# A change to a kernel

A Trainium2 kernel in raw Bass. Each change is traced through the code before it is run; then its result is given, and at the end why.

## The inputs

From the reference program:

~~~python
kernel_name = 'mk_gnn_preln_d2_gnn_r8_7c408c'
~~~

The reference program's inputs, by name, type and shape:

~~~text
x: float32 [6250, 256]
src: int32 [200000]
dst: int32 [200000]
edge_attr_64: float32 [200000, 64]
edge_type_16: int32 [200000]
edge_weight1: float32 [200000, 1]
L0_gnn_Wq: float32 [256, 256]
L0_gnn_Wk: float32 [256, 256]
L0_gnn_Wv: float32 [256, 256]
L0_gnn_W1: float32 [64, 256]
L0_gnn_b1: float32 [256]
L0_gnn_W2: float32 [256, 8]
L0_gnn_b2: float32 [8]
L0_gnn_Wo: float32 [256, 256]
L0_gnn_bo: float32 [256]
L1_gnn_weight: float32 [16, 256, 256]
L1_gnn_gate_weight: float32 [16, 256, 1]
~~~

## The kernel

This version passes the check below. Parts that the changes do not touch are left out, as marked.

~~~python
from contextlib import ExitStack
import concourse.bass as bass
from concourse import mybir
F32 = mybir.dt.float32
BF16 = mybir.dt.bfloat16
I32 = mybir.dt.int32
ALU = mybir.AluOpType
ACT = mybir.ActivationFunctionType
AX = mybir.AxisListType
P = 128
N, E, D, H, FE, RELS = 6250, 200000, 256, 8, 64, 16
HD = D // H
HD1 = HD + 1
BLOCKS = -(-N // P)
NPAD = BLOCKS * P
LAST_ROWS = N - (BLOCKS - 1) * P
GE = 2 * P
GROUPS = 16 * BLOCKS
FULL_GROUPS = E // GE
TAIL = E - FULL_GROUPS * GE
EPAD = GROUPS * GE
U = 4
STEPS = GROUPS + BLOCKS - 1
ITERS = STEPS // U
CHUNKS = GROUPS // U
TSTEPS = STEPS + U
TCOLS = 2 * TSTEPS
GCOLS = 2 * GROUPS
PADNODE = NPAD - 1
BIG = 1.0e30
EPS = 1.0e-5
Q32 = P // U
R = 8
CH = STEPS // R
KV = D + H * HD1
PENS = 770
LINE = 44
LINES = 160
WIN = 16 * (2 + 1 + 2 + U)
assert STEPS % (2 * R) == 0 and GROUPS % U == 0 and GROUPS * GE >= E and PADNODE >= N
def wait(eng, sem, value):
    if isinstance(value, int) and value <= 0:
        return
    eng.wait_ge(sem, value)
def hold(eng, sem, value, passed):
    eng.wait_ge(sem, value)
    eng.sem_inc(passed, 1)
def build(nc, x, src, dst, edge_attr, edge_type, edge_weight, wq, wk, wv, w1, b1, w2, b2, wo, bo,
          rel_w, gate_w, out):
    kv_d = nc.dram_tensor("kv_d", [NPAD, KV], F32, kind="Internal").ap()
    dstrow_d = nc.dram_tensor("dstrow_d", [TSTEPS, 2 * P], BF16, kind="Internal").ap()
    pens_d = nc.dram_tensor("pens_d", [TSTEPS, PENS], BF16, kind="Internal").ap()
    line_d = nc.dram_tensor("line_d", [1, CH, LINES], F32, kind="Internal").ap()
    src_d = nc.dram_tensor("src_d", [P, TCOLS], I32, kind="Internal").ap()
# ... lines 55 to 61 stand in the diff
            return ctx.enter_context(nc.sbuf_tensor(name, shape, dt))
        t = {}
        t["dst"] = sb("t_dst", [P, TCOLS])
        t["steps"] = sb("t_steps", [P, TSTEPS], I32)
        t["block"] = t["steps"][0:1, :]
        t["groups"] = t["steps"][32:33, :]
        t["gbase"] = t["steps"][64:65, 0:CH]
        t["iota"] = sb("t_iota", [P, P])
        t["node"] = sb("t_node", [P, 1])
        t["ident"] = sb("t_ident", [P, P])
        t["eps"] = sb("t_eps", [P, 1])
        t["one"] = sb("t_one", [P, 1])
        edge_tables(nc, t, src, dst, edge_type, edge_weight, dstrow_d, pens_d, line_d, src_d, rel_d, norm_d, past_d)
        with ExitStack() as att_ctx:
            att = att_ctx.enter_context(nc.sbuf_tensor("att", [P, BLOCKS, H, HD1], F32, side="right"))
            with nc.sbuf_tensor("q", [P, BLOCKS, D], F32) as q:
                node_projections(nc, t, q, att, x, wq, wk, wv, kv_d)
                attend(nc, t, q, att, edge_attr, w1, b1, w2, b2, kv_d, mlp_d, dstrow_d, pens_d, line_d, src_d)
            with nc.sbuf_tensor("x1", [P, BLOCKS, D], F32) as x1:
                messages(nc, t, att, x1, x, wo, bo, rel_w, gate_w, msg_d)
                att_ctx.close()
                message_sums(nc, t, x1, msg_d, rel_d, norm_d, past_d, out)
def phase(nc):
    ctx = ExitStack()
    sems = []
    def clear():
        nc.clear_and_free_semaphores(sems)
        nc.all_engine_barrier()
    ctx.callback(clear)
    def sb(name, shape, dt=F32):
        return ctx.enter_context(nc.sbuf_tensor(name, shape, dt))
    def ps(name, shape, dt=F32):
        return ctx.enter_context(nc.psum_tensor(name, shape, dt))
    def sem(name, n=None):
        if n is None:
            sems.append(nc.alloc_semaphore(name))
            return sems[-1]
        return [sem(f"{name}{i}") for i in range(n)]
    return ctx, sb, ps, sem
def edge_tables(nc, t, src, dst, edge_type, edge_weight, dstrow_d, pens_d, line_d, src_d, rel_d, norm_d, past_d):
    ctx, sb, ps, sem = phase(nc)
    J = -(-GROUPS // P)
    FULL_J = FULL_GROUPS // P
    REST = FULL_GROUPS - FULL_J * P
    PADROWS = GROUPS - FULL_J * P
    with ctx:
# ... lines 108 to 146 left out
        turned = [ps(f"turned{i}", [P, 512]) for i in range(4)]
        count = [ps(f"count{i}", [P, 512]) for i in range(2)]
        joint = [ps(f"joint{i}", [P, 512]) for i in range(2)]
# ... lines 150 to 185 left out
        def _(sp):
# ... lines 187 to 203 left out
            with nc.allow_non_contiguous_dma(reason="784 numbers"):
                sp.dma_start(past_d[:, 0:FULL_J * P].rearrange("a (j p) -> (a p) j", p=P), past[:, 0:FULL_J]).then_inc(stored, 16)
                sp.dma_start(past_d[:, FULL_J * P:GROUPS].rearrange("a p -> p a"), past[0:PADROWS, FULL_J:FULL_J + 1]).then_inc(stored, 16)
# ... lines 207 to 234 left out
        def _(pe):
# ... lines 236 to 246 left out
            for n, (f, to, half, k) in enumerate(jobs):
                if n >= 4:
                    pe.wait_ge(turned_taken if n >= 8 else dst_taken, n - 7 if n >= 8 else n - 3)
                if n < STEP_JOBS:
                    for i, (j, a, b) in enumerate(spans(half, BLOCKS - 1)):
                        rows = P if j < FULL_J else PADROWS
                        last = nc.tensor.matmul(turned[n % 4][:, a - half * HS:b - half * HS], f[0:rows, j, k::2], pick[0:rows, j, a:b],
                                                start=(i == 0), stop=(b == half * HS + HS), skip_group_check=True)
# ... lines 255 to 262 left out
            def on_line(to, half, column, shift, first, last):
                parts = [(j, max(a, j * P + shift), b) for j, a, b in spans(half, BLOCKS - 1 + shift) if max(a, j * P + shift) < b]
                for i, (j, a, b) in enumerate(parts):
                    rows = P if j < FULL_J else PADROWS
                    done = nc.tensor.matmul(to[0:1, a - half * HS:b - half * HS], column[0:rows, j:j + 1], pick[0:rows, j, a - shift:b - shift],
                                            start=(first and i == 0), stop=(last and i == len(parts) - 1), skip_group_check=True)
# ... lines 269 to 284 left out
        def _(act):
            for n, (f, to, half, k) in enumerate(jobs):
# ... lines 287 to 289 left out
                a, b = (half * HS, half * HS + HS) if n < STEP_JOBS else (half * HG, min(half * HG + HG, GROUPS))
# ... lines 291 to 300 left out
        def _(dve):
# ... lines 302 to 333 left out
            for half in range(2):
# ... lines 335 to 339 left out
                nc.vector.tensor_scalar(t["gbase"][:, c0:c1], count[half][64:65, R * c0 - a:HS:R][:, 0:c1 - c0], float(GROUPS - R), None, ALU.min)
# ... lines 341 to 370 left out
            nc.vector.tensor_scalar(base[:, :, :], step_of(grpf, 0)[:, :, 0:1], float(GROUPS - R), None, ALU.min)
# ... lines 372 to 384 left out
def blocks_loop(eng, body, last=BLOCKS):
# ... lines 386 to 392 left out
def node_projections(nc, t, q, att, x, wq, wk, wv, kv_d):
    ctx, sb, ps, sem = phase(nc)
# ... lines 395 to 401 left out
    with ctx:
# ... lines 403 to 411 left out
        turned = [ps(f"xT{i}", [P, 512]) for i in range(2)]
        qq = [ps(f"qq{i}", [P, 512]) for i in range(3)]
        kv = [ps(f"kv{i}", [P, 512]) for i in range(3)]
# ... lines 415 to 436 left out
        def _(sp):
            def load(i):
# ... lines 439 to 441 left out
                rows = x[bass.ds(i * (B * P), full * P), :].rearrange("(j p) d -> p j d", p=P)
# ... lines 443 to 450 left out
            def stores(i):
                for j in range(B):
                    n = B * i + j
                    sp.wait_ge(kv_ready, n + 1)
                    sp.dma_start(kv_d[bass.ds(n * P, P), :], kvo[:, j, :]).then_inc(kv_stored[j], 16)
# ... lines 456 to 471 left out
        def _(dve):
# ... lines 473 to 490 left out
            def iteration(i, more):
                for j in range(B):
                    if more:
# ... lines 494 to 497 left out
                        elif j == 2:
# ... lines 499 to 501 left out
                        elif j == 3:
                            aggregate(i + 1, (3, 4, 5, 6))
                        elif j == 5:
# ... lines 505 to 507 left out
                        elif j == 6:
# ... lines 509 to 522 left out
        def _(act):
            def root(i):
                act.wait_ge(mv_ready, B * (i + 1))
                nc.scalar.activation(std[:, :, :], mv[:, :, 1:2], ACT.Sqrt, bias=t["eps"][:, 0:1]).then_inc(std_ready, 1)
            def take_turned(n, j):
                act.wait_ge(turned_ready, n + 1)
                wait(act, proj_ready, n + 1 - BACK[j])
                nc.scalar.activation(hT[:, SLOT[j], :, :], turned[TURN[j]][:, 0:2 * P].rearrange("p (c n) -> p c n", c=2),
                                     ACT.Relu).then_inc(hT_ready, 1)
            def iteration(i, more):
                for j in range(B):
# ... lines 534 to 540 left out
                    nc.scalar.activation(q[:, bass.ds(n, 1), :].rearrange("p a d -> p (a d)"), qq[s][:, 0:D], ACT.Copy,
# ... lines 542 to 551 left out
        @block.tensor
        def _(pe):
            def turn(n, j):
                pe.wait_ge(xn_ready, n + 1)
                wait(pe, hT_ready, n + 1 - TURN_BACK[j])
                for c in range(2):
                    last = nc.tensor.transpose(turned[TURN[j]][:, c * P:(c + 1) * P], xn[:, j, c * P:(c + 1) * P], t["ident"][:, :])
                last.then_inc(turned_ready, 1)
            def iteration(i, more):
                for j in range(B):
                    n = B * i + j
                    s = SLOT[j]
                    if j < B - 1 or more:
                        turn(n + 1, (j + 1) % B)
                    pe.wait_ge(hT_ready, n + 1)
                    wait(pe, kv_ready, n + 1 - BACK[j])
                    for c in range(2):
                        nc.tensor.matmul(qq[s][:, 0:D], hT[:, s, c, :], w[:, c, 0:D], start=(c == 0), stop=(c == 1))
                    for c in range(2):
                        last = nc.tensor.matmul(kv[s][:, :], hT[:, s, c, :], w[:, c, D:3 * D], start=(c == 0), stop=(c == 1))
                    last.then_inc(proj_ready, 1)
            pe.wait_ge(w_in, 48)
            turn(0, 0)
            batches(pe, iteration)
IN_RANGE = "counted on the chip: s - BLOCKS < group(s) <= s and below GROUPS, block(s) = s - group(s)"
def block_of(nc, eng, t, s):
    return nc.values_load(t["block"][0:1, bass.ds(s, 1)], engines=(eng.engine,), min_val=0, max_val=BLOCKS - 1,
                          skip_runtime_bounds_check_because=IN_RANGE)
IN_RANGE = "counted on the chip: s - BLOCKS < group(s) <= s and below GROUPS, block(s) = s - group(s)"
def block_of(nc, eng, t, s):
    return nc.values_load(t["block"][:, bass.ds(s, 1)], engines=(eng.engine,), min_val=0, max_val=BLOCKS - 1,
                          skip_runtime_bounds_check_because=IN_RANGE)
SLOTS = 2 * R
LATE = R + 3
PICKS = 4
HOTS2 = 2
PASSES = STEPS // SLOTS
def attend(nc, t, q, att, edge_attr, w1, b1, w2, b2, kv_d, mlp_d, dstrow_d, pens_d, line_d, src_d):
    ctx, sb, ps, sem = phase(nc)
    RH = R * H
    with ctx:
        w1s = sb("w1s", [P, D])
        w2s = sb("w2s", [P, 2, Q32])
        b1s = sb("b1s", [P, 2])
# ... lines 596 to 603 stand in the diff
        far_dst = sb("far_dst", [P, 2, P])
        onehot = sb("onehot", [P, HOTS2, 2, P])
        idx = sb("idx", [P, 2, 2 * R], I32)
# ... lines 607 to 613 stand in the diff
        less_head = sb("less_head", [RH, R, H])
        place = sb("place", [RH, R, H])
        firstmax = sb("firstmax", [1, H, R])
        fwd = sb("fwd", [RH, GE])
        top = sb("top", [RH, GE])
        lastmax = sb("lastmax", [1, H, R + 1])
        carried = sb("carried", [1, H, R + 1])
        onward = sb("onward", [1, H, R])
        before = sb("before", [1, RH])
        after = sb("after", [1, RH])
        newmax = sb("newmax", [1, H])
        fall = sb("fall", [1, H])
        first_node = sb("first_node", [1, P])
        ends = sb("ends", [RH, 2])
        wgt = sb("wgt", [P, 2, 2, R, H])
        scale = sb("scale", [P, H])
        p_hid = [ps(f"p_hid{i}", [P, 512]) for i in range(2)]
        p_mlp = ps("p_mlp", [P, 512])
        p_q = [ps(f"p_q{i}", [P, 512]) for i in range(2)]
        sums = [ps(f"sums{i}", [P, 512]) for i in range(2)]
        p_soft = ps("p_soft", [P, 512])
        p_score = p_soft[0:RH, 0:GE]
        p_back = p_soft[:, GE:GE + 2 * RH]
        p_line = p_soft[0:1, GE + 2 * RH:GE + 4 * RH]
        p_ends = p_soft[0:RH, GE + 2 * RH:GE + 2 * RH + 2]
        p_scale = p_soft[:, GE + 2 * RH + H:GE + 2 * RH + 2 * H]
        w_in = sem("w1_in")
        w2_cleared = sem("w2_cleared")
        cleared = sem("at_cleared")
# ... lines 643 to 650 stand in the diff
        dsts_in = sem("dsts_in", 2)
        idx_in = sem("kv_idx_in", 2)
        emlp_in = sem("emlp_in")
        pens_in = sem("pens_in")
        line_in = sem("line_in")
        shift_in = sem("shift_in")
        place_ready = sem("place_ready")
        gathered = sem("kv_in", SLOTS)
        far_ready = sem("far_ready")
        pick_ready = sem("pickT_ready")
        fard_ready = sem("fard_ready")
        hot_ready = sem("hot_ready")
        q_done = sem("q_done")
        prod_done = sem("prod_done")
        dots_done = sem("dots_done")
        score_done = sem("score_done")
        fwd_done = sem("fwd_done")
        top_done = sem("top_done")
        line_up = sem("line_up")
        link = sem("line_link")
        line_done = sem("line_done")
        line_down = sem("line_down")
        ends_link = sem("ends_link")
        drop_done = sem("drop_done")
        drop_turned = sem("drop_turned")
        scale_ready = sem("scale_ready")
        wgt_ready = sem("wgt_ready")
        weighed = sem("weighed")
        summed = sem("summed")
        added = sem("added")
        scaled = sem("scaled")
        pool_go = sem("at_pool_go")
        dve_go = sem("at_dve_go")
        pe_go = sem("at_pe_go")
        block = ctx.enter_context(nc.Block())
        acc = att[:, :, :, :].rearrange("p b h c -> p b (h c)")
        chunks = edge_attr[0:FULL_GROUPS * GE, :].rearrange("(g p k) f -> p g (k f)", p=P, k=2)
        def first(i):
            return isinstance(i, int) and i == 0
        def passes(eng, body):
            body(0)
            with eng.Fori(1, CHUNKS // 4 - 2) as i:
                body(i)
            for i in range(CHUNKS // 4 - 2, PASSES + 1):
                body(i)
        def is_step(s):
            return not isinstance(s, int) or 0 <= s < STEPS
        def is_chunk(c):
            return not isinstance(c, int) or 0 <= c < CH
        def is_quad(m):
            return not isinstance(m, int) or 0 <= m < CHUNKS
        @block.sync
        def _(sp):
            def load_dsts(i, pair):
                if not first(i):
                    sp.wait_ge(pick_ready, U * i + 2 * pair + 2 - U)
                two = dstrow_d[bass.ds(U * i + 2 * pair, 2), :].rearrange("(a s) e -> a (s e)", a=1)
                sp.dma_start(dsts[:, 2 * pair:2 * pair + 2, :].rearrange("p s e -> p (s e)"),
                             two.to_broadcast([P, 4 * P])).then_inc(dsts_in[pair], 16)
            def load_idx(c, half):
                if not (isinstance(c, int) and c < 2):
                    sp.wait_ge(prod_done, R * (c - 1))
                sp.dma_start(idx[:, half, :], src_d[:, bass.ds(2 * R * c, 2 * R)]).then_inc(idx_in[half], 16)
            def load_ef(m):
                if not first(m):
                    sp.wait_ge(ef_turned, m)
                if isinstance(m, int) and m == CHUNKS - 1:
                    g = U * m
                    sp.dma_start(raw[:, 0:FULL_GROUPS - g, :], chunks[:, g:FULL_GROUPS, :]).then_inc(ef_in, 16)
                    sp.dma_start(raw[0:TAIL // 2, FULL_GROUPS - g, :],
                                 edge_attr[FULL_GROUPS * GE:E, :].rearrange("(p k) f -> p (k f)", k=2)).then_inc(ef_in, 16)
                else:
# ... lines 723 to 729 stand in the diff
                    sp.wait_ge(score_done, c)
# ... lines 731 to 737 stand in the diff
                    sp.wait_ge(drop_done, c)
                sp.dma_start(pens[:, :], pens_d[bass.ds(R * c, R), :].unsqueeze(1).to_broadcast([R, H, PENS])).then_inc(pens_in, 16)
                sp.dma_start(line[:, :], line_d[:, bass.ds(c, 1), 0:LINES - R].rearrange("a c e -> a (c e)")).then_inc(line_in, 16)
            def body(i):
                for v in range(U):
                    m = U * i + v
                    if is_step(U * m + U):
                        load_dsts(m + 1, 0)
# ... lines 746 to 758 stand in the diff
            for k in range(2):
                sp.dma_start(w1s[k * FE:(k + 1) * FE, :], w1[:, :]).then_inc(w_in, 16)
            with nc.allow_non_contiguous_dma(reason="256 numbers"):
                sp.dma_start(b1s[:, :], b1.rearrange("(c p) -> p c", p=P)).then_inc(w_in, 16)
                sp.wait_ge(w2_cleared, 2)
                for half in range(2):
                    sp.dma_start(w2s[:, half, 0:Q32:Q32 // H], w2[half * P:(half + 1) * P, :]).then_inc(w_in, 16)
                for g in range(U):
# ... lines 767 to 774 stand in the diff
        def _(pool):
            def body(i):
                for u in range(SLOTS):
                    if not is_step(SLOTS * i + u):
                        return
                    half = u // R
                    if u % R == 0:
                        hold(pool, idx_in[half], 16 * (i + 1), pool_go)
                    if not first(i):
                        hold(pool, summed, SLOTS * i + u + 1 - SLOTS, pool_go)
                    for k in range(2):
                        c = 2 * (u % R) + k
                        pool.indirect_dma_start(rows[:, u, k, :], None, kv_d[:, :],
                                                bass.IndirectOffsetOnAxis(idx[:, half, c:c + 1], 0)).then_inc(gathered[u], 16)
            pool.memset(w2s[:, :, :], 0.0).then_inc(w2_cleared, 1)
            pool.memset(b2s[:, :], 0.0).then_inc(w2_cleared, 1)
            pool.memset(lastmax[:, :, 0:1], -BIG).then_inc(cleared, 1)
            pool.memset(after[:, :], -BIG).then_inc(cleared, 1)
            for h in range(H):
                pool.memset(less_head[:, :, h:h + 1], -float(h)).then_inc(cleared, 1)
            passes(pool, body)
        @block.scalar
        def _(act):
# ... lines 798 to 814 stand in the diff
                    act.wait_ge(dsts_in[u // 2], 16 * (n + 1))
                if not first(s):
                    act.wait_ge(pick_ready, s)
                nc.scalar.activation(far_node[:, :], dsts[:, u, :], ACT.Abs, scale=-1.0, bias=t["node"][:, 0:1]).then_inc(far_ready, 1)
            def pick(s, u):
                act.wait_ge(far_ready, s + 1)
                if not (isinstance(s, int) and s < PICKS):
                    act.wait_ge(q_done, s + 1 - PICKS)
                nc.scalar.activation(pickT[:, u, :], far_node[:, :], ACT.Relu, scale=-1.0,
                                     bias=t["one"][:, 0:1]).then_inc(pick_ready, 1)
            def measure_dst(s):
                if not first(s):
                    act.wait_ge(hot_ready, s)
                for k in range(2):
                    nc.scalar.activation(far_dst[:, k, :], t["iota"][:, :], ACT.Abs, scale=-1.0,
                                         bias=t["dst"][:, bass.ds(2 * s + k, 1)]).then_inc(fard_ready, 1)
            def hot(s, x):
                act.wait_ge(fard_ready, 2 * s + 2)
                if not (isinstance(s, int) and s < HOTS2):
                    act.wait_ge(summed, s + 1 - HOTS2)
                nc.scalar.activation(onehot[:, x, :, :], far_dst[:, :, :], ACT.Relu, scale=-1.0,
                                     bias=t["one"][:, 0:1]).then_inc(hot_ready, 1)
            def weights(c, x):
                act.wait_ge(drop_turned, c + 1)
                if not first(c):
                    act.wait_ge(scaled, c)
                nc.scalar.activation(scale[:, :], p_scale, ACT.Exp).then_inc(scale_ready, 1)
                if not (isinstance(c, int) and c < 2):
                    act.wait_ge(weighed, R * (c - 1))
                nc.scalar.activation(wgt[:, x, :, :, :].rearrange("p k r h -> p k (r h)"),
                                     p_back.rearrange("p (k e) -> p k e", k=2), ACT.Exp).then_inc(wgt_ready, 1)
            def body(i):
                for u in range(SLOTS):
                    s = SLOTS * i + u
                    m = U * i + u // U
                    c = 2 * i + u // R - 1
                    if is_step(s + 3):
# ... lines 852 to 864 stand in the diff
                        hot(s - LATE, (u - LATE) % HOTS2)
                    if u % R == 3 and is_chunk(c):
                        weights(c, (u // R - 1) % 2)
            for s in range(3):
                measure(s, s, 0)
# ... lines 870 to 904 stand in the diff
                pe.wait_ge(pick_ready, s + 1)
                if not (isinstance(s, int) and s < 2):
                    pe.wait_ge(prod_done, s - 1)
                for k in range(2):
                    last = nc.tensor.matmul(p_q[u % 2][:, k * D:(k + 1) * D], pickT[:, u % PICKS, k * P:(k + 1) * P],
# ... lines 910 to 916 stand in the diff
                    hold(pe, wgt_ready, c, pe_go)
# ... lines 918 to 925 stand in the diff
                nc.tensor.transpose(p_line[:, RH:2 * RH], top[:, GE - 1:GE], t["ident"][0:RH, 0:RH]).then_inc(line_up, 1)
            def down(c):
                hold(pe, line_done, c + 1, pe_go)
                nc.tensor.transpose(p_ends[:, 0:1], before[:, :], t["ident"][0:1, 0:1])
                nc.tensor.transpose(p_ends[:, 1:2], after[:, :], t["ident"][0:1, 0:1])
                nc.tensor.matmul(p_scale, first_node[:, :], fall[:, :], start=True, stop=True).then_inc(line_down, 1)
            def turn_drop(c):
                hold(pe, drop_done, c + 1, pe_go)
                for k in range(2):
                    last = nc.tensor.transpose(p_back[:, k * RH:(k + 1) * RH], fwd[:, k::2], t["ident"][0:RH, 0:RH])
                last.then_inc(drop_turned, 1)
            def add_up(s, u):
                pe.wait_ge(hot_ready, s + 1)
                pe.wait_ge(weighed, s + 1)
                if not (isinstance(s, int) and s < 2):
                    pe.wait_ge(added, s - 1)
                for k in range(2):
                    last = nc.tensor.matmul(sums[u % 2][:, 0:KV - D], onehot[:, u % HOTS2, k, :], rows[:, u % SLOTS, k, D:KV],
                                            start=(k == 0), stop=(k == 1))
                last.then_inc(summed, 1)
            def body(i):
                for u in range(SLOTS):
                    s = SLOTS * i + u
                    m = U * i + u // U
                    c = 2 * i + u // R - 1
                    if is_step(s + 1):
                        select(s + 1, u + 1)
                    if is_chunk(c) and u % R < 4:
                        if u % R == 0:
                            score(c, (u // R - 1) % 2)
                        elif u % R == 1:
                            up(c)
                        elif u % R == 2:
# ... lines 959 to 974 stand in the diff
            pe.wait_ge(w_in, WIN)
            turn_ef(0)
# ... lines 977 to 984 stand in the diff
            def dot(s, u, n, x):
                dve.wait_ge(q_done, s + 1)
                dve.wait_ge(gathered[u], 32 * (n + 1))
                if not first(s):
                    dve.wait_ge(dots_done, s)
                nc.vector.tensor_tensor(prod[:, :, :], p_q[u % 2][:, :].rearrange("p (k d) -> p k d", k=2), rows[:, u, :, 0:D],
                                        ALU.mult).then_inc(prod_done, 1)
                dve.wait_ge(prod_done, s + 1)
                if u % R == 0 and not (isinstance(s, int) and s < 2 * R):
                    dve.wait_ge(score_done, n * 2 + u // R - 1)
                nc.vector.tensor_reduce(dots[:, x, :, u % R, :], prod[:, :, :].rearrange("p k (h c) -> p k h c", h=H),
                                        AX.X, ALU.add).then_inc(dots_done, 1)
            def scans(c):
                hold(dve, score_done, c + 1, dve_go)
                hold(dve, pens_in, 16 * (c + 1), dve_go)
                if not first(c):
                    hold(dve, drop_turned, c, dve_go)
                nc.vector.tensor_tensor_scan(fwd[:, :], pens[:, 0:GE], p_score, -BIG, ALU.add, ALU.max).then_inc(fwd_done, 1)
                hold(dve, fwd_done, c + 1, dve_go)
                nc.vector.tensor_tensor_scan(top[:, ::-1], pens[:, 1:GE + 1][:, ::-1], fwd[:, ::-1], -BIG, ALU.add, ALU.max).then_inc(top_done, 1)
            LINKS = 9
            def chain(c, s0):
                def linked(n, scan=False):
                    if scan:
                        hold(dve, link, LINKS * c + n, dve_go)
                    else:
                        dve.wait_ge(link, LINKS * c + n)
                flat = lambda x: x[:, :, :].rearrange("a h r -> a (h r)")
                by_head = lambda x: x.rearrange("a (r h) -> a h r", h=H)
                pen = lambda x, w: line[:, x:x + w].unsqueeze(1).to_broadcast([1, H, w])
                hold(dve, line_in, 16 * (c + 1), dve_go)
                dve.wait_ge(line_up, c + 1)
                nc.vector.tensor_copy(lastmax[:, :, 1:R + 1], by_head(p_line[:, RH:2 * RH])).then_inc(link, 1)
                nc.vector.tensor_copy(firstmax[:, :, :], by_head(p_line[:, 0:RH])[:, :, ::-1]).then_inc(link, 1)
                nc.vector.tensor_scalar(first_node[:, :], t["iota"][0:1, :], t["dst"][0:1, bass.ds(2 * s0, 1)], None,
                                        ALU.is_equal).then_inc(link, 1)
                linked(1, True)
                nc.vector.tensor_tensor_scan(flat(carried), line[:, 0:H * (R + 1)], flat(lastmax), -BIG, ALU.add, ALU.max).then_inc(link, 1)
                linked(2, True)
                nc.vector.tensor_tensor_scan(flat(onward), line[:, H * (R + 1):H * (2 * R + 1)], flat(firstmax), -BIG, ALU.add, ALU.max).then_inc(link, 1)
                linked(4)
                nc.vector.tensor_tensor(by_head(before[:, :]), carried[:, :, 0:R], pen(136, R), ALU.add).then_inc(link, 1)
                nc.vector.tensor_copy(lastmax[:, :, 0:1], carried[:, :, R:R + 1]).then_inc(link, 1)
# ... lines 1028 to 1034 left out
            def put(c):
                dve.wait_ge(shift_in, 16 * (c + 1))
                if not first(c):
                    dve.wait_ge(score_done, c)
                nc.vector.scalar_tensor_tensor(out=place[:, :, :], in0=shift[:, :].unsqueeze(2).to_broadcast([RH, R, H]),
                                               scalar=t["node"][0:RH, 0:1], in1=less_head[:, :, :], op0=ALU.subtract,
                                               op1=ALU.is_equal).then_inc(place_ready, 1)
            def drop(c):
# ... lines 1043 to 1051 left out
                nc.vector.tensor_tensor(fwd[:, :], p_score, top[:, :], ALU.subtract).then_inc(drop_done, 1)
# ... lines 1053 to 1057 left out
            def rescale(s, c):
                b = block_of(nc, dve, t, s)
                dve.wait_ge(scale_ready, c + 1)
                if not first(s):
                    dve.wait_ge(added, s)
                to = att[:, bass.ds(b, 1), :, :].rearrange("p b h c -> p (b h) c")
                nc.vector.tensor_tensor(to, to, scale[:, :].unsqueeze(2).to_broadcast([P, H, HD1]), ALU.mult).then_inc(scaled, 1)
            def add(s, u, c):
# ... lines 1066 to 1069 left out
                if not first(s):
                    dve.wait_ge(added, s)
                to = acc[:, bass.ds(b, 1), :]
                nc.vector.tensor_tensor(to, to, sums[u % 2][:, 0:KV - D].unsqueeze(1), ALU.add).then_inc(added, 1)
            def body(i):
                for u in range(SLOTS):
# ... lines 1076 to 1081 left out
                    if is_chunk(c) and u % R < 3:
                        if u % R == 0:
                            scans(c)
                        elif u % R == 1:
# ... lines 1086 to 1101 left out
GTURNS = GROUPS // RING
# ... lines 1103 to 1106 left out
assert STEPS % RING == 0 and GROUPS % RING == 0 and TSTEPS >= STEPS
def messages(nc, t, att, x1, x, wo, bo, rel_w, gate_w, msg_d):
    ctx, sb, ps, sem = phase(nc)
    QUARTERS = 4
    with ctx:
# ... lines 1112 to 1129 left out
        p_oT = ps("p_oT", [P, 512])
        p_o = ps("p_o", [P, 512])
        p_xT = ps("p_xT", [P, 512])
        p_g = ps("p_g", [P, 512])
        p_m = [ps(f"p_m{i}", [P, 512]) for i in range(4)]
# ... lines 1135 to 1170 left out
        def _(sp):
            def load(b, s, n, rows=P):
                wait(sp, x1_ready, b - 1)
                sp.dma_start(xin[0:rows, s, :], x[bass.ds(b * P, rows), :]).then_inc(x_in[s], 16)
            def store(b):
                for q in range(QUARTERS):
# ... lines 1177 to 1179 left out
                    sp.dma_start(table[bass.ds(b * P, P), 4 * q:4 * q + 4, :], msg[:, 4 * q:4 * q + 4, :]).then_inc(msg_stored[q], 16)
# ... lines 1181 to 1215 left out
        def _(dve):
            def normalise(b, s, n):
                a = att[:, bass.ds(b, 1), :, :].rearrange("p b h c -> p (b h) c")
# ... lines 1219 to 1223 left out
            def residual(b, s, n):
                to = x1[:, bass.ds(b, 1), :].rearrange("p b d -> p (b d)")
# ... lines 1226 to 1232 left out
            def layer_norm(b, s, n):
                to = x1[:, bass.ds(b, 1), :].rearrange("p b d -> p (b d)")
# ... lines 1235 to 1260 left out
        def _(act):
# ... lines 1262 to 1264 left out
            def root(b, s, n):
                act.wait_ge(ln_link, 3 * b + 2)
                nc.scalar.activation(std[:, :], mv[:, 1:2], ACT.Sqrt, bias=t["eps"][:, 0:1]).then_inc(std_ready, 1)
            def take_hT(b, s, n):
                act.wait_ge(xT_done, b + 1)
                nc.scalar.activation(hT[:, s, :, :], p_xT[:, 0:2 * P].rearrange("p (c n) -> p c n", c=2), ACT.Relu).then_inc(hT_ready, 1)
# ... lines 1271 to 1358 left out
def group_sums(nc, t, x1, msg_d, rel_d, norm_d, past_d, agg, out):
    ctx, sb, ps, sem = phase(nc)
    with ctx:
# ... lines 1362 to 1365 left out
        past = sb("m_past", [1, GROUPS], I32)
        sums = [ps(f"m_sums{i}", [P, 512]) for i in range(BANKS)]
# ... lines 1368 to 1387 left out
        def _(pool):
            def body(i):
                for u in range(RING):
# ... lines 1391 to 1394 left out
                    for k in range(2):
                        c = 2 * (u % 2) + k
                        pool.indirect_dma_start(rows[:, u, k, :], None, msg_d[:, :],
                                                bass.IndirectOffsetOnAxis(idx[:, u // 2, c:c + 1], 0)).then_inc(gathered[u], 16)
            turns(pool, body, GTURNS)
        @block.sync
        def _(sp):
            def free(g):
                done = nc.values_load(past[:, bass.ds(g, 1)], engines=(sp.engine,), min_val=1, max_val=STEPS,
                                      skip_runtime_bounds_check_because=IN_RANGE)
                hold(sp, summed, done & 1023, freed)
            def body(i):
                for v in range(PAIRS_IN_RING):
# ... lines 1408 to 1411 left out
                    sp.dma_start(idx[:, v, :], rel_d[:, bass.ds(2 * g, 4)]).then_inc(idx_in[v], 16)
# ... lines 1413 to 1415 left out
                    elif v == 0:
# ... lines 1417 to 1428 left out
        def _(act):
            def body(i):
                for u in range(RING):
                    g = RING * i + u
                    act.wait_ge(gathered[u], 32 * (i + 1))
                    for k in range(2):
                        last = nc.scalar.activation(rows[:, u, k, :], rows[:, u, k, :], ACT.Copy, scale=norm[:, bass.ds(2 * g + k, 1)])
# ... lines 1436 to 1439 left out
        def _(pe):
            def body(i):
                for u in range(RING):
                    s = RING * i + u
                    groups = nc.values_load(t["groups"][:, bass.ds(s, 1)], engines=(pe.engine,), min_val=1, max_val=GROUPS,
# ... lines 1445 to 1449 left out
                    for k in range(2):
                        last = nc.tensor.matmul(sums[u % BANKS][:, 0:D], onehot[:, u % HOTS, k, :],
                                                rows[:, bass.ds((groups + RING - 1) & (RING - 1), 1), k, :].rearrange("p a d -> p (a d)"),
# ... lines 1453 to 1456 left out
        def _(dve):
            def prepare(i, u):
# ... lines 1459 to 1461 left out
                nc.vector.tensor_tensor(onehot[:, u % HOTS, :, :], t["iota"][:, :].unsqueeze(1).to_broadcast([P, 2, P]),
                                        t["dst"][:, bass.ds(2 * s, 2)].unsqueeze(2).to_broadcast([P, 2, P]),
                                        ALU.is_equal).then_inc(onehot_ready, 1)
            def add(s, u):
# ... lines 1466 to 1469 left out
                to = agg[:, bass.ds(b, 1), :]
                nc.vector.tensor_tensor(to, to, sums[u % BANKS][:, 0:D].unsqueeze(1), ALU.add).then_inc(added, 1)
                if isinstance(s, int) and s >= GROUPS - 1:
                    leave(s - GROUPS + 1, s)
# ... lines 1474 to 1497 left out
def kernel(**inputs):
# ... lines 1499 to 1504 left out
    for name in _INS:
        a = _np.ascontiguousarray(inputs[name])
        arrays[f"in_{name}_dram"] = a
        args.append(nc.dram_tensor(f"in_{name}_dram", a.shape, _mybir.dt.from_np(a.dtype), kind="ExternalInput").ap())
    args.append(nc.dram_tensor("out_0_dram", (N, D), F32, kind="ExternalOutput").ap())
# ... lines 1510 to 1512 left out
~~~

## The check

Each version is built for the chip and then run in the instruction-level simulator with its race detector on. The run must end, and the outputs must be finite and agree with the reference within bounds. A version can fail by a data race, a semaphore race, a deadlock, NaN or inf, wrong values, a read of memory that it has not written, or a refusal by the build. The simulator fills memory that was never written with NaN and refuses most reads of bytes that still belong to an earlier tile.

## Change 1, to the kernel above

~~~diff
--- before.py
+++ after.py
@@ -55,7 +55,7 @@
     rel_d = nc.dram_tensor("rel_d", [P, GCOLS], I32, kind="Internal").ap()
     norm_d = nc.dram_tensor("norm_d", [P, GCOLS], F32, kind="Internal").ap()
     past_d = nc.dram_tensor("past_d", [1, GROUPS], I32, kind="Internal").ap()
-    mlp_d = nc.dram_tensor("mlp_d", [GROUPS * H, GE], F32, kind="Internal").ap()
+    mlp_d = nc.dram_tensor("mlp_d", [GROUPS * 2 * H, P], F32, kind="Internal").ap()
     msg_d = nc.dram_tensor("msg_d", [RELS * NPAD, D], F32, kind="Internal").ap()
     with ExitStack() as ctx:
         def sb(name, shape, dt=F32):
@@ -596,8 +596,8 @@
         b2s = sb("b2s", [P, 1])
         raw = sb("ef_raw", [P, U, P])
         efT = sb("efT", [P, U, P])
-        hid = sb("hid", [P, 2, U, P])
-        mlp = sb("mlp", [P, P, 2])
+        hid = sb("hid", [P, 2, 2, 2, P])
+        mlp = sb("mlp", [P, 2, P])
         dsts = sb("dsts", [P, U, 2 * P], BF16)
         far_node = sb("far_node", [P, 2 * P])
         pickT = sb("pickT", [P, PICKS, 2 * P])
@@ -607,7 +607,7 @@
         rows = sb("kv_rows", [P, SLOTS, 2, KV])
         prod = sb("prod", [P, 2, D])
         dots = sb("dots", [P, 2, 2, R, H])
-        emlp = sb("emlp", [RH, GE])
+        emlp = sb("emlp", [RH, 2, P])
         pens = sb("pens", [RH, PENS], BF16)
         line = sb("line", [1, LINES - R])
         shift = sb("shift", [RH, R])
@@ -643,8 +643,8 @@
         ef_in = sem("ef_in")
         ef_turned = sem("ef_turned")
         efT_ready = sem("efT_ready")
-        hid_done = sem("hid_done", 2)
-        hid_ready = sem("hid_ready", 2)
+        hid_done = sem("hid_done")
+        hid_ready = sem("hid_ready")
         mlp_done = sem("mlp_done")
         mlp_taken = sem("mlp_taken")
         mlp_stored = sem("mlp_stored")
@@ -723,7 +723,8 @@
                     sp.dma_start(raw[:, :, :], chunks[:, bass.ds(U * m, U), :]).then_inc(ef_in, 16)
             def store_mlp(m):
                 sp.wait_ge(mlp_taken, m + 1)
-                sp.dma_start(mlp_d[bass.ds(U * H * m, U * H), :], mlp[0:P:Q32 // H, :, :].rearrange("r p k -> r (p k)")).then_inc(mlp_stored, 16)
+                sp.dma_start(mlp_d[bass.ds(2 * U * H * m, 2 * U * H), :].rearrange("(j r) e -> r j e", j=2),
+                             mlp[0:P:Q32 // H, :, :]).then_inc(mlp_stored, 16)
             def load_chunk(c, quads):
                 sp.wait_ge(mlp_stored, 16 * quads)
                 if not first(c):
@@ -731,7 +732,9 @@
                     sp.wait_ge(place_ready, c)
                 g = nc.values_load(t["gbase"][:, bass.ds(c, 1)], engines=(sp.engine,), min_val=0, max_val=GROUPS - R,
                                    skip_runtime_bounds_check_because=IN_RANGE)
-                sp.dma_start(emlp[:, :], mlp_d[bass.ds(H * g, RH), :]).then_inc(emlp_in, 16)
+                rows_of = mlp_d[bass.ds(2 * H * g, 2 * RH), :].rearrange("(r k h) e -> k r h e", k=2, h=H)
+                for k in range(2):
+                    sp.dma_start(emlp[:, k, :], rows_of[k]).then_inc(emlp_in, 16)
                 sp.dma_start(shift[:, :], line_d[:, bass.ds(c, 1), LINES - R:LINES].rearrange("a c e -> (a c) e")
                              .to_broadcast([RH, R])).then_inc(shift_in, 16)
                 if not first(c):
@@ -746,13 +749,13 @@
                         load_dsts(m + 1, 1)
                     if v % 2 == 0 and is_chunk(2 * i + v // 2 + 1):
                         load_idx(2 * i + v // 2 + 1, (v // 2 + 1) % 2)
+                    if is_quad(m + 2):
+                        load_ef(m + 2)
+                    if is_quad(m):
+                        store_mlp(m)
                     if v % 2 == 1 and is_chunk(2 * i + v // 2):
                         quads = m + 1 if not isinstance(m, int) else min(m + 1, CHUNKS)
                         load_chunk(2 * i + v // 2, quads)
-                    if is_quad(m + 3):
-                        load_ef(m + 3)
-                    if is_quad(m + 1):
-                        store_mlp(m + 1)
             load_idx(0, 0)
             for pair in range(2):
                 load_dsts(0, pair)
@@ -767,8 +770,6 @@
                     sp.dma_start(b2s[g * Q32:(g + 1) * Q32:Q32 // H, :], b2.rearrange("(h a) -> h a", a=1)).then_inc(w_in, 16)
             load_ef(0)
             load_ef(1)
-            store_mlp(0)
-            load_ef(2)
             passes(sp, body)
             sp.wait_ge(mlp_stored, 16 * CHUNKS)
         @block.gpsimd
@@ -798,17 +799,16 @@
             def take_ef(m):
                 act.wait_ge(ef_turned, m + 1)
                 nc.scalar.activation(efT[:, :, :], p_hid[0][:, :].rearrange("p (g e) -> p g e", g=U), ACT.Copy).then_inc(efT_ready, 1)
-            def take_hidden(m, half):
-                act.wait_ge(hid_done[half], m + 1)
-                for k in range(2):
-                    nc.scalar.activation(hid[:, k, :, :], p_hid[k][:, :].rearrange("p (g e) -> p g e", g=U), ACT.Relu,
-                                         bias=b1s[:, half:half + 1]).then_inc(hid_ready[half], 1)
+            def take_hidden(pair):
+                act.wait_ge(hid_done, pair + 1)
+                for half in range(2):
+                    nc.scalar.activation(hid[:, half, :, :, :], p_hid[half][:, :].rearrange("p (k g e) -> p k g e", k=2, g=2), ACT.Relu,
+                                         bias=b1s[:, half:half + 1]).then_inc(hid_ready, 1)
             def take_mlp(m):
                 act.wait_ge(mlp_done, m + 1)
                 if not first(m):
                     act.wait_ge(mlp_stored, 16 * m)
-                nc.scalar.activation(mlp[:, :, :].rearrange("r p k -> r k p"),
-                                     p_mlp[:, 0:2 * P].rearrange("r (k p) -> r k p", k=2),
+                nc.scalar.activation(mlp[:, :, :], p_mlp[:, 0:2 * P].rearrange("r (j p) -> r j p", j=2),
                                      ACT.Identity, bias=b2s[:, :]).then_inc(mlp_taken, 1)
             def measure(s, u, n):
                 if u % 2 == 0:
@@ -852,13 +852,12 @@
                         measure(s + 3, (u + 3) % U, m + (u % U + 3) // U)
                     if is_step(s - LATE):
                         measure_dst(s - LATE)
-                    if is_quad(m + 1):
-                        if u % U < 2:
-                            take_hidden(m + 1, u % U)
-                        elif u % U == 2:
-                            take_mlp(m + 1)
-                    if u % U == 3 and is_quad(m + 2):
-                        take_ef(m + 2)
+                    if u % U == 0 and is_quad(m + 1):
+                        take_ef(m + 1)
+                    if u % U == 1 and is_quad(m):
+                        take_mlp(m)
+                    if u % 2 == 1 and is_quad(m + 1):
+                        take_hidden(2 * (m + 1) + u % U // 2)
                     if is_step(s + 3):
                         pick(s + 3, (u + 3) % PICKS)
                     if is_step(s - LATE):
@@ -870,35 +869,39 @@
                 pick(s, s)
             act.wait_ge(w_in, WIN)
             take_ef(0)
-            take_hidden(0, 0)
-            take_hidden(0, 1)
-            take_mlp(0)
-            take_ef(1)
+            take_hidden(0)
+            take_hidden(1)
             passes(act, body)
         @block.tensor
         def _(pe):
             def turn_ef(m):
                 pe.wait_ge(ef_in, 16 * (m + 1) if not (isinstance(m, int) and m == CHUNKS - 1) else 16 * (CHUNKS + 1))
+                if not first(m):
+                    pe.wait_ge(hid_ready, 4 * m - 1)
                 for g in range(U):
                     last = nc.tensor.transpose(p_hid[0][:, g * P:(g + 1) * P], raw[:, g, :], t["ident"][:, :])
                 last.then_inc(ef_turned, 1)
-            def hidden(m, half):
-                if half == 0:
+            def hidden(m, j):
+                if j == 0:
                     pe.wait_ge(efT_ready, m + 1)
-                for k in range(2):
-                    last = nc.tensor.matmul(p_hid[k][:, :], w1s[k * FE:(k + 1) * FE, half * P:(half + 1) * P],
-                                            efT[k * FE:(k + 1) * FE, :, :], start=True, stop=True)
-                last.then_inc(hid_done[half], 1)
-            def mlp_out(m, half):
-                if half == 0 and not first(m):
+                if not (first(m) and j == 0):
+                    pe.wait_ge(hid_ready, 4 * m + 2 * j)
+                for half, k in ((0, 0), (1, 1), (1, 0), (0, 1)):
+                    last = nc.tensor.matmul(p_hid[half][:, k * GE:(k + 1) * GE], w1s[k * FE:(k + 1) * FE, half * P:(half + 1) * P],
+                                            efT[k * FE:(k + 1) * FE, 2 * j:2 * j + 2, :], start=True, stop=True)
+                last.then_inc(hid_done, 1)
+            def mlp_out(m, j):
+                if j == 0 and not first(m):
                     pe.wait_ge(mlp_taken, m)
-                pe.wait_ge(hid_ready[half], 2 * m + 2)
-                for k in range(2):
-                    for g in range(U):
-                        last = nc.tensor.matmul(p_mlp[g * Q32:(g + 1) * Q32, k * P:(k + 1) * P], w2s[:, half, :],
-                                                hid[:, k, g, :], start=(half == 0 and k == 0), stop=(half == 1),
-                                                skip_group_check=True)
-                if half == 1:
+                pe.wait_ge(hid_ready, 4 * m + 2 * j + 2)
+                for half in range(2):
+                    for g in range(2):
+                        for k in range(2):
+                            c = 2 * g + k
+                            last = nc.tensor.matmul(p_mlp[c * Q32:(c + 1) * Q32, j * P:(j + 1) * P], w2s[:, half, :],
+                                                    hid[:, half, k, g, :], start=(half == 0), stop=(half == 1),
+                                                    skip_group_check=True)
+                if j == 1:
                     last.then_inc(mlp_done, 1)
             def select(s, u):
                 b = block_of(nc, pe, t, s)
@@ -910,7 +913,7 @@
                                             q[:, bass.ds(b, 1), :], start=True, stop=True)
                 last.then_inc(q_done, 1)
             def score(c, x):
-                pe.wait_ge(emlp_in, 16 * (c + 1))
+                pe.wait_ge(emlp_in, 32 * (c + 1))
                 hold(pe, place_ready, c + 1, pe_go)
                 hold(pe, dots_done, R * (c + 1), pe_go)
                 if not first(c):
@@ -918,8 +921,10 @@
                 for k in range(2):
                     nc.tensor.matmul(p_score[:, k::2], dots[:, x, k, :, :].rearrange("p r h -> p (r h)"), t["ident"][:, :],
                                      start=(k == 0), stop=False, skip_group_check=True)
-                nc.tensor.matmul(p_score, place[:, :, :].rearrange("g r h -> g (r h)"), emlp[:, :], start=False, stop=True,
-                                 skip_group_check=True).then_inc(score_done, 1)
+                for k in range(2):
+                    last = nc.tensor.matmul(p_score[:, k::2], place[:, :, :].rearrange("g r h -> g (r h)"), emlp[:, k, :],
+                                            start=False, stop=(k == 1), skip_group_check=True)
+                last.then_inc(score_done, 1)
             def up(c):
                 hold(pe, top_done, c + 1, pe_go)
                 nc.tensor.transpose(p_line[:, 0:RH], top[:, 0:1], t["ident"][0:RH, 0:RH])
@@ -959,16 +964,14 @@
                             down(c)
                         else:
                             turn_drop(c)
-                    if is_quad(m + 1):
-                        if u % U == 0:
-                            hidden(m + 1, 0)
-                        elif u % U == 1:
-                            mlp_out(m + 1, 0)
-                            hidden(m + 1, 1)
-                        elif u % U == 2:
-                            mlp_out(m + 1, 1)
-                    if u % U == 2 and is_quad(m + 2):
-                        turn_ef(m + 2)
+                    if u % U == 0 and is_quad(m + 1):
+                        turn_ef(m + 1)
+                    if u % U == 1 and is_quad(m):
+                        mlp_out(m, 1)
+                    if u % U == 3 and is_quad(m + 1):
+                        mlp_out(m + 1, 0)
+                    if u % 2 == 1 and is_quad(m + 1):
+                        hidden(m + 1, u % U // 2)
                     if is_step(s - LATE - 1):
                         add_up(s - LATE - 1, u - LATE - 1)
             select(0, 0)
@@ -977,8 +980,6 @@
             hidden(0, 0)
             mlp_out(0, 0)
             hidden(0, 1)
-            mlp_out(0, 1)
-            turn_ef(1)
             passes(pe, body)
         @block.vector
         def _(dve):
~~~

### Trace

1. Hunks in order.
- `mlp_d` becomes [GROUPS·2·H, P] = [12544, 128], the same byte count.
- `hid` becomes [P,2,2,2,P], `mlp` [P,2,P] and `emlp` [RH,2,P], all with the same bytes.
- `hid_done` and `hid_ready` become single semaphores.
- `store_mlp` and `load_chunk` get new access patterns, and `emlp_in` now rises by 32 per chunk.
- The SP loop loads `m + 2`, stores `m`, and does both before `load_chunk`. The SP prologue shrinks.
- ACT: `take_hidden(pair)` reads bank `p_hid[half]`. `take_mlp` changes layout, and the schedule moves later by about a quad.
- PE: `turn_ef` gains a wait, `hidden(m, j)` fills banks by half, and `mlp_out(m, j)` writes 128 columns of `p_mlp` per j. `score` gets two place matmuls. Loop and prologue are rearranged.

2. Constants: BLOCKS 49, GROUPS 784, STEPS 832, CHUNKS 196, CH 104, RH 64. Passes are body(0), a loop over i = 1..46, then 47..52. The symbolic part reaches m = 187 at most, so `load_ef(m + 2)` reaches 189 there. Quad 195 is handled with Python integers, and its 16·197 wait on `ef_in` still matches its two DMAs.

3. Does the data land in the right place? `raw` columns are (k f), so `efT[k*FE.., 2j:2j+2, :]` holds groups 2j and 2j+1. `p_hid[half]` column is k·256 + g·128 + e, which is the `"p (k g e)"` that ACT reads. `mlp_out` puts g,k at partitions 32·(2g+k), with head h at +4h. `store_mlp` takes 32 rows r = 8(2g+k)+h into DRAM row 64m + 32j + r = 16·(4m+2j+g) + 8k + h. `load_chunk` reads `"(r k h) e -> k r h e"` from 16g, so `emlp[8r+h, k, :]` is group g+r, parity k, head h. `place` selects row shift+h, with `less_head` = -h. The columns `p_score[:, k::2]` match. The layout is consistent.

4. Is a [8,8,128] source legal for a [64,128] destination? The line for `pens` already pairs [64,770] with `to_broadcast([R, H, PENS])`, and the element counts agree (8192).

5. `score` accumulation: the dots matmul k=0 has `start=True` and clears the bank's bits for partitions 0-63. k=1 overwrites the odd columns, whose bits are clear. Each place matmul then adds on its own columns, whose bits are set, so four matmuls give the same sum as before.

6. `p_mlp`: is a partial sum lost? Each c is its own 32-partition quadrant. By the Trainium skill's PSUM page, a starting matmul clears bits over bank × written quadrants and leaves data. For quadrant c, half 0 starts and half 1 adds, and the starts between them touch other quadrants. j=1 clears the bits of j=0's finished columns but keeps their data.

7. `p_hid` reuse. Each pair adds 2 to `hid_ready`. `hidden(m, j)` waits 4m+2j, which is every earlier pair taken: 2 for (0,1), 4 for (1,0). `turn_ef(m)` waits 4m-1, which means the last half-0 read of `p_hid[0]` is done, while half 1 reads another bank. Then `hidden(m, 0)` waits `efT_ready` m+1 before overwriting the transposes.

8. `efT` and `hid` overwrites. `take_ef(m)` follows `turn_ef(m)`, which needed a take after `hid_done` 2m, so `hidden(m-1, 1)` has read `efT`. `take_hidden(p+1)` waits for a hidden that stands behind `mlp_out` of pair p on PE: `mlp_out(0,0)` before `hidden(0,1)`, and `mlp_out(m,1)` before `hidden(m+1,0)` at u%4 = 1. Matmuls complete in program order, so `hid` is free.

9. Start-up. PE runs turn 0, hidden(0,0), mlp_out(0,0), hidden(0,1). ACT runs take_ef(0) and pairs 0 and 1, bringing `hid_ready` to 4. In body(0), u=0: `turn_ef(1)` needs 3, met. u=1: `mlp_out(0,1)` needs 4, met, then `mlp_done` = 1. ACT at u=1 does `take_mlp(0)`, then pair 2 after `hidden(1,0)`. u=3: `mlp_out(1,0)` needs 6, met. The prologue's `load_ef(1)` needs only turn 0.

10. Does SP deadlock in a middle pass i? `load_chunk(2i)` at m = 4i+1 needs 4i+2 stores. The last follows `mlp_out(4i+1, 1)` at step 16i+5, and `score(2i)` is at step 16i+8. It also needs `drop_done` 2i, from chunk 2i-1, whose PE stages run at steps 16i..16i+3. `load_dsts(4i+2)`, which ACT wants at 16i+5, is issued earlier in that SP iteration. `load_ef(m+2)` needs turn m+1 at step 4m. At v=2 `load_idx` needs `prod_done` 16i+8, which precedes score by its own `dots_done` need. The cycle does not close. Parts of DVE's loop are left out, but the change does not alter them.

11. Last trip: m = 195 stores quad 195, and later chunks use `min(m+1, 196)`. The final wait 16·196 matches 196 stores.

12. Does chunk c's window exceed its stores? Step 8c+7 has group at most 8c+7, quad 2c+1, and quads is 2c+2.

13. Semaphore sharing: `emlp_in` gets two DMAs per chunk and PE waits for the whole 32(c+1). The next pair waits `score_done` c. `mlp_stored` has one store in flight, because `take_mlp(m)` waits 16·m. No partial count passes.

14. Row tiles. `hidden` issues (0,0), (1,1), (1,0), (0,1). k picks SBUF partitions 0-63 or 64-127, hence different row tiles, while half picks the bank. (1,1) and (1,0) are adjacent, in different row tiles and the same bank `p_hid[1]`, with no semaphore between. The old code gave each k its own bank. The skill's PSUM page says row tiles may not access one bank at the same time and that software must keep them apart. On silicon, (1,0) may start when (0,0) frees its rows, just before (1,1) ends. The columns are disjoint (256-511 against 0-255) and each matmul starts its own group, so order alone cannot change the values. Whether the simulator reports overlap inside one engine, whose matmuls it may run in program order, no printed line settles.

15. Weighing: layout, counts and progress all close. The riskiest new access is the `(1, 1), (1, 0)` pair into `p_hid[1]`. Its bytes are disjoint and on one in-order queue, and the reader waits `hid_done` on the last of the four. A bank-conflict report there is the one credible failure. The forecast is a pass, with that as the reservation.

Verdict before the run: it passes the check (chance of passing: 66 in 100).

### Result

The version failed with a data race.

~~~text
PsumBankConflict: PSUM bank conflict (core 0): PE WRITE(p_hid1) and the earlier PE WRITE(p_hid1) both use PSUM bank 1, partitions 0-31, and nothing orders them: the earlier instruction is PE instruction #427 and engine PE is only synchronized with PE instructions through #425. PSUM collision: two Tensor Engine matmuls from different row tiles (stationary operands at SBUF partitions 64 and 0, tiling mode 64x128) write the same PSUM bank quadrant (partitions 0-127 and 0-127) without ordering. The PE array runs different row tiles of one tiling mode concurrently; on trn2 this is NRT error 1004 (PSUM_COLLISION) at 4 or more fp32 columns per matmul and silently wrong sums at 1-2 columns.
Prior Instruction I-4846 :  PE Matmult out=[dt.float32@p_hid1_set+256:[[512, 128], [1, 256]]] in=[dt.float32@efT_set+32768:[[512, 64], [1, 256]], dt.float32@w1s_set+16512:[[256, 64], [1, 128]]] start_tensor_calc=True stop_tensor_calc=True tile_size=(64, 128) tile_position=(64, 0) 
Current Instruction I-4847 :  PE Matmult out=[dt.float32@p_hid1_set:[[512, 128], [1, 256]]] in=[dt.float32@efT_set:[[512, 64], [1, 256]], dt.float32@w1s_set+128:[[256, 64], [1, 128]]] start_tensor_calc=True stop_tensor_calc=True tile_size=(64, 128) tile_position=(0, 0) 
~~~

## Trying a fix

Step 14 found this: I-4846 is `(1, 1)` at `tile_position=(64, 0)`, I-4847 is `(1, 0)` at `(0, 0)`, both in `p_hid1`. `(0, 0)` and `(0, 1)` share `p_hid[0]` likewise. One counted PE wait between the two couples orders both and keeps the bank per half.

~~~diff
--- before.py
+++ after.py
@@ -646,4 +646,5 @@
         hid_done = sem("hid_done")
         hid_ready = sem("hid_ready")
+        hid_split = sem("hid_split")
         mlp_done = sem("mlp_done")
         mlp_taken = sem("mlp_taken")
@@ -888,4 +889,7 @@
                     pe.wait_ge(hid_ready, 4 * m + 2 * j)
                 for half, k in ((0, 0), (1, 1), (1, 0), (0, 1)):
+                    if (half, k) == (1, 0):
+                        last.then_inc(hid_split, 1)
+                        pe.wait_ge(hid_split, 2 * m + j + 1)
                     last = nc.tensor.matmul(p_hid[half][:, k * GE:(k + 1) * GE], w1s[k * FE:(k + 1) * FE, half * P:(half + 1) * P],
                                             efT[k * FE:(k + 1) * FE, 2 * j:2 * j + 2, :], start=True, stop=True)
~~~

The increment sits on the `(1, 1)` matmul, behind `(0, 0)`, so `(1, 0)` and `(0, 1)` start after both writes. Each `hidden` adds one, and `2 * m + j + 1` counts exactly those; the next increment follows the wait on PE. One semaphore is added where the change freed two. The stop came early, so a later fault in the moved loop schedule could still show; the printed waits close, which makes a pass likely. Chance of passing: 83 in 100.

The patched version passed the check.

The run confirms that the patched version ends with correct values and no reported race; it was not run on a chip. The patch cures the fault, with bank per half and two activations per pair kept. It gives up any overlap between the first couple of matmuls and the second. That the wait is also needed for `(0, 0)` and `(0, 1)`, no run tested alone.

## Why change 1 failed

The deciding rule is in the Trainium skill's PSUM page: different row tiles may not access one bank × quadrant at the same time, and software must order them. Disjoint columns do not help. Before the change `p_hid[k]` gave each row tile its own bank, so queue order was enough.

A chip could meet the fault: the page measured error 1004 for such writes at 4 or more columns, and these write 256.

The trace in hindsight. Step 14 found the exact pair, then argued it away: "The columns are disjoint (256-511 against 0-255) and each matmul starts its own group, so order alone cannot change the values." The hazard is simultaneous access, not the order of values.

Step 14's own remark that "The old code gave each k its own bank" named the protection that the change removed.

The step did not mention that (0,1) likewise returns to the bank of (0,0) from another row tile; the patched version's wait covers that pair too. Step 15's "on one in-order queue" closes nothing: matmuls start and complete in order, yet different row tiles overlap.

The counts in steps 2, 7, 10 and 12 hold on a recount.

To carry over. When a change remaps matmuls whose operands start at different partitions (row tiles), list bank and row tile for each one: two different row tiles of one tiling mode writing one bank × quadrant need a wait or an explicit drain that orders them, even at disjoint columns.
